# A change to a kernel

A Trainium2 kernel in raw Bass. Each change is traced through the code before it is run; then its result is given, and at the end why.

## The inputs

The reference program's inputs, by name, type and shape:

~~~text
x: float32 [625, 512]
src: int32 [20625]
dst: int32 [20625]
edge_type_4: int32 [20625]
edge_weight: float32 [20625]
L0_gnn_W_self: float32 [512, 512]
L0_gnn_b_self: float32 [512]
L0_gnn_W_rel: float32 [4, 512, 512]
L0_gnn_b_rel: float32 [4, 512]
L0_gnn_ln1_g: float32 [512]
L0_gnn_ln1_b: float32 [512]
L0_gnn_ln2_g: float32 [512]
L0_gnn_ln2_b: float32 [512]
L0_gnn_W_ffn1: float32 [512, 1024]
L0_gnn_b_ffn1: float32 [1024]
L0_gnn_W_ffn2: float32 [1024, 512]
L0_gnn_b_ffn2: float32 [512]
~~~

## The kernel

This version passes the check below. Parts that the changes do not touch are left out, as marked.

~~~python
from contextlib import ExitStack
import concourse.bass as bass
from concourse import mybir
F32 = mybir.dt.float32
F32R = mybir.dt.float32r
F16 = mybir.dt.float16
I32 = mybir.dt.int32
ALU = mybir.AluOpType
ACT = mybir.ActivationFunctionType
AX = mybir.AxisListType
P = 128
EPS = 1e-5
TO_INTEGER = 1.5 * 2.0 ** 23
def gnn_layer(nc, x, src, dst, etype, ew, W_self, b_self, W_rel, b_rel, ln1_g, ln1_b, ln2_g, ln2_b,
              W1, b1, W2, b2, out):
    N, D = x.shape
    E = src.shape[0]
    R = W_rel.shape[0]
    F = W1.shape[1]
    KD = D // P
    KF = F // P
    NT = 5
    TN = N // NT
    TP = TN + TN % 2
    TR = NT * R
    SPANS = [(0, TN - TN % 16), (TN - TN % 16, TN)]
    ROWS_IN = 16 * len(SPANS)
    EC = E // TN
    ES = 33
    EG = EC // ES
    EK = P
    EW = ES * (EG - 1) + EK
    assert EC * TN == E and EG * ES == EC
    BW = 25
    HB = TN // BW
    NB = NT * HB
    SW = 2
    SL = -(-BW // SW)
    NS = NB * SL
    SLOT_COLS = [(SW * j, min(BW, SW * (j + 1))) for j in range(SL)]
    GROUPS = [[0, 1, 2], [3, 4]]
    NG = len(GROUPS)
    LG = max(len(blocks) for blocks in GROUPS)
    ROW0 = R * N // 2
    K_STEP = SW + 2
    G_STEP = BW + 2
    FAR = 2000
    NF = 4
    assert ROW0 <= 1250 and G_STEP * TR <= 2048 and NS <= 512
    assert TN * NT == N and BW * HB == TN and TR * BW <= 512 and SW % 2 == 0
    SUMS = TN + 1
    OW = SUMS
    UC = 1024
    STAGES = 3
    WRING = 3
    RING = 2
    FG = [(0, 3 * TP), (3 * TP, 2 * TP)]
    UB = 6
    WARM = [10, 3, 2]
    SUM_ROWS = [0, 32, 64]
    BK = SUM_ROWS[-1] + TR
    base = nc.sbuf_base + (-nc.sbuf_base) % 64
    def sb(name, shape, dt, kb):
        return nc.alloc_sbuf_tensor_at(name, shape, dt, offset=base + int(kb * 1024))
# ... lines 65 to 69 left out
    AT = [[sb("AT0_hi", [P, TR, TN], F32R, 132), sb("AT0_lo", [P, TR, TN], F32R, 142)],
          [sb("AT1_hi", [P, TR, TN], F32R, 112), sb("AT1_lo", [P, TR, TN], F32R, 122)]]
    x1 = sb("x1", [P, NT, D], F32, 152)
    bself_bc = sb("bself_bc", [P, D], F32, 162)
    g1_bc = sb("g1_bc", [P, D], F32, 164)
# ... lines 75 to 86 left out
    ident = sb("ident", [P, P], F32, 202.5)
    ones = sb("ones", [P, P], F32, 203)
    small = sb("small", [P, 192], F32, 203.5)
    f_i32 = sb("f_i32", [P, 8], I32, 204.25)
# ... lines 91 to 95 left out
    DF = sb("DF", [P, NF, EW + EW % 2], F16, 64.25)
# ... lines 97 to 140 left out
    gkey = small[:, 129:130]
    vsum = small[:, 132:134]
    wmax = small[0:TN, 136:137]
    pow2 = small[:, 137:138]
    scale = small[:, 138:139]
    vdiff = small[:, 160:161]
    ps = nc.alloc_psum_tensor("ps", [P, 8, 512], F32)
    hT_all = hT[:, :, 0:4 * NT * TN].rearrange("p h (a k c m) -> p h a k c m", a=2, k=2, c=NT)
    ctx = ExitStack()
    with ctx:
        def sem(name):
            return ctx.enter_context(nc.semaphore(name))
# ... lines 153 to 155 left out
        tails = sem("tails")
        x_in = [sem(f"x_in{c}") for c in range(NT)]
        consts_in = sem("consts_in")
        brel_in = sem("brel_in")
# ... lines 160 to 176 left out
        picked = sem("picked")
        keyed = sem("keyed")
        w_pairs = sem("w_pairs")
        viol = sem("viol")
        vcnt = sem("vcnt")
        regs_in = sem("regs_in")
        xrstd = sem("xrstd")
# ... lines 184 to 192 left out
        self_ev = sem("self_ev")
        T_ps = sem("T_ps")
        T_a = sem("T_a")
        T_b = sem("T_b")
# ... lines 197 to 234 left out
        block = ctx.enter_context(nc.Block())
# ... lines 236 to 239 left out
        U_SELF = len(units)
        for r in range(R):
            for k in range(0, KD, 2):
                units.append((W_rel[r].rearrange("(k p) n -> p k n", p=P)[:, k:k + 2, :],
                              wring[:, len(units) % WRING, 0], wring[:, len(units) % WRING, 1]))
        U_REL = len(units)
        for k in range(KD):
            units.append((W1[k * P:(k + 1) * P, :], W1_hi[:, k, :], W1_lo[:, k, :]))
        U_W1 = len(units)
        for k in range(0, KF, 2):
            units.append((W2.rearrange("(k p) n -> p k n", p=P)[:, k:k + 2, :],
                          W2_hi[:, k:k + 2, :], W2_lo[:, k:k + 2, :]))
        NU = len(units)
        def stage_view(u):
            v = stage[u % STAGES][:, :]
            return v if U_REL <= u < U_W1 else v.rearrange("p (k n) -> p k n", k=2)
        def f32(ap):
            return ap.bitcast(F32)
        def group_of(n, g):
            return NG * n + g + 1
        def unit_read(engine, u):
            if u % 2 == 0:
                engine.wait_ge(unit_done, u // 2 + 1)
            elif u < U_SELF:
                engine.wait_ge(self_ps, NT)
            else:
                engine.wait_ge(T_ps, NT * ((u - U_SELF) // 2 + 1))
        LAST = [blocks[-1] for blocks in GROUPS]
        def block_used(engine, b):
            n, i = b // HB, b % HB
            if i in LAST:
                engine.wait_ge(A_ps, group_of(n, LAST.index(i)))
            else:
                engine.wait_ge(blk_used, (HB - NG) * n + i - len([j for j in LAST if j < i]) + 1)
        def A_banks(g):
            return ps[:, NT:NT + len(GROUPS[g]), :]
        def A_bank(i):
            return ps[:, NT + GROUPS[0 if i in GROUPS[0] else 1].index(i), :]
        def h_bank(c):
            return ps[:, NT + c % 2, :]
        def agg_bank(c):
            return ps[:, c % 2, :]
        DEG, TURN = ps[:, 2, :], ps[:, 3, :]
        WSUM = ps[:, 7, 511:512]
        COUNT = ps[:, 7, 504:506]
        F_ps, D_ps, WH_ps = ps[0:EK, NT, 0:NS], ps[0:EK, NT + 1, 0:NS], ps[0:EK, NT + 2, 0:NS]
        LH = (NS + 1) // 2
        WL_ps = [ps[0:EK, NT, NS:NS + LH], ps[0:EK, NT + 1, NS:NS + NS - LH]]
        def U_bank(i):
            return ps[:, [4, 5, 6, 7, 1, 0][i % UB], :]
        def ybank(c):
            return ps[:, [2, 3, 4][c % 3], :]
        @block.sync
        def _(sp):
            def load_x(c):
                for p0, p1 in SPANS:
                    sp.dma_start(x1[p0:p1, c, :], x[c * TN + p0:c * TN + p1, :]).then_inc(x_in[c], 16)
            def load(u):
                if u >= STAGES:
                    sp.wait_ge(w_lo, u - STAGES + 1)
                sp.dma_start(stage_view(u), units[u][0]).then_inc(stage_in[u % STAGES], 16)
            def sums_by_relation(c):
                sp.wait_ge(A_a, group_of(c, NG - 1))
                sp.wait_ge(A_b, group_of(c, NG - 1))
                if c >= 2:
                    sp.wait_ge(agg_ps, c - 1)
                for row, half in zip(SUM_ROWS, (0, 1, 0)):
                    sp.dma_start(f32(sums[row:row + TR, c % 2, :]),
                                 f32(AT[c % 2][half][SUMS:SUMS + 1, :, :])).then_inc(sums_in[c % 2], 16)
            for c in range(3):
                load_x(c)
            load(0)
            for c in range(3, NT):
                load_x(c)
            load(1)
            sp.wait_ge(tails, 1)
            for f, vec, signal in ((1, dst, dst_in), (3, ew.bitcast(I32), w_in), (0, src, src_in), (2, etype, src_in)):
                flat = vec.rearrange("(p e) -> p e", p=TN)
                sp.dma_start(raw[0:TN, f, 0:EC], flat).then_inc(signal, 16)
                sp.dma_start(raw[0:TN - 1, f, EC:EW], flat[1:TN, 0:EW - EC]).then_inc(signal, 16)
            load(2)
            for buf, vec in ((bself_bc, b_self), (g1_bc, ln1_g), (b1_bc, ln1_b)):
                row = vec.rearrange("(a d) -> a d", a=1)
                sp.dma_start(buf[:, :], row.broadcast_to([P, D])).then_inc(consts_in, 16)
            with nc.allow_non_contiguous_dma("bias by partition"):
                sp.dma_start(bf1, b1.rearrange("(f p) -> p f", p=P)).then_inc(consts_in, 16)
            sp.wait_ge(blk_iotas, 3)
            for row in SUM_ROWS:
                for r in range(R):
                    sp.dma_start(brel_raw[row + r * NT:row + (r + 1) * NT, :],
                                 b_rel[r:r + 1, :].broadcast_to([NT, D])).then_inc(brel_in, 16)
            for u in range(STAGES, U_REL):
                load(u)
            sums_by_relation(0)
            for u in range(U_REL, U_REL + STAGES):
                load(u)
            for c in range(1, NT):
                sums_by_relation(c)
            for u in range(U_REL + STAGES, NU):
                load(u)
            sp.wait_ge(agg_ps, NT)
            for c in range(NT):
                for p0, p1 in SPANS:
                    sp.dma_start(x_again[p0:p1, c, :], x[c * TN + p0:c * TN + p1, :]).then_inc(late_in, 16)
            for buf, vec in ((g2_bc, ln2_g), (b2_bc, ln2_b), (bf2_bc, b2)):
                row = vec.rearrange("(a d) -> a d", a=1)
                sp.dma_start(buf[:, :], row.broadcast_to([P, D])).then_inc(late_in, 16)
            for c in range(NT):
                sp.wait_ge(y_out, c + 1)
                for p0, p1 in SPANS:
                    sp.dma_start(out[c * TN + p0:c * TN + p1, :], ybuf[p0:p1, c % 2, :]).then_inc(out_done[c % 2], 16)
            for i in range(2):
                sp.wait_ge(out_done[i], ROWS_IN * len(range(i, NT, 2)))
        @block.gpsimd
        def _(pool):
            chain = [0]
            def link(ins):
                chain[0] += 1
                ins.then_inc(pchain, 1)
                pool.wait_ge(pchain, chain[0])
            g = nc.gpsimd
            g.memset(ones[:, :], 1.0).then_inc(blk_iotas, 1)
            g.memset(raw[:, 1, EC:EW], FAR)
            g.memset(raw[:, 0, EC:EW], 0)
            g.memset(raw[:, 2:4, EC:EW], 0).then_inc(tails, 1)
            g.memset(mhalf, -0.5)
            g.memset(f32(sums[:, :, :]), 0.0)
            link(g.memset(ident[:, :], 0.0))
            g.affine_select(out=ident[:, :], in_=ident[:, :], compare_op=ALU.not_equal, fill=1.0, base=0,
                            pattern=[[-1, P]], channel_multiplier=1).then_inc(blk_iotas, 1)
            g.memset(brel_raw[:, :], 0.0).then_inc(blk_iotas, 1)
            g.iota(slot_d[:, :], [[BW, NB], [SW, SL]], base=0, channel_multiplier=0,
                   allow_small_or_imprecise_dtypes=True).then_inc(iotas, 1)
            g.iota(iota_p[:, :], [[1, P]], base=-ROW0, channel_multiplier=0, allow_small_or_imprecise_dtypes=True)
            link(g.memset(wid[:, :], float(SW)))
            g.memset(wid[:, :].rearrange("p (b j) -> p b j", j=SL)[:, :, SL - 1:SL], float(SLOT_COLS[-1][1] - SLOT_COLS[-1][0]))
            link(g.memset(eqp[:, :, :, OW:P], 0.0))
            g.memset(eqp[:, :, :, SUMS:SUMS + 1], 1.0)
            link(g.memset(ghot[:, :], 0.0))
            g.memset(ghot[:, SUMS:SUMS + 1], 1.0)
            g.memset(zeros[:, :], 0.0)
            g.iota(iota_gen[:, :, :], [[G_STEP, TR], [1, BW]], base=0, channel_multiplier=0,
                   allow_small_or_imprecise_dtypes=True)
            g.iota(iota_q[:, :, :], [[K_STEP, TR], [1, SW]], base=0, channel_multiplier=0,
                   allow_small_or_imprecise_dtypes=True).then_inc(iotas, 1)
            pool.wait_ge(xmean, NT)
            link(g.tensor_scalar(var_e, mv[:, :, 1], EPS, None, ALU.add))
            g.tensor_tensor(rstd, var_e, mhalf, ALU.pow).then_inc(xrstd, 1)
            for c in range(NT):
                pool.wait_ge(ln1_v, c + 1)
                g.tensor_scalar(ve1[0:TN, c:c + 1], mv1[0:TN, c, 1:2], EPS, None, ALU.add).then_inc(ln1_s, 1)
                pool.wait_ge(ln1_s, c + 1)
                g.tensor_tensor(rs1[0:TN, c:c + 1], ve1[0:TN, c:c + 1], mhalf[0:TN, 0:1], ALU.pow).then_inc(ln1_r, 1)
            for c in range(NT):
                b = c % 2
                pool.wait_ge(ln2_v, c + 1)
                link(g.tensor_scalar(ve2[0:TN, b:b + 1], mv2[0:TN, b, 1:2], EPS, None, ALU.add))
                g.tensor_tensor(rs2[0:TN, b:b + 1], ve2[0:TN, b:b + 1], mhalf[0:TN, 0:1], ALU.pow).then_inc(ln2_r, 1)
        @block.scalar
        def _(act):
            a = nc.scalar
            def high_part(u):
                act.wait_ge(stage_in[u % STAGES], 16 * (u // STAGES + 1))
                if WRING <= u < U_REL:
                    unit_read(act, u - WRING)
                if u == U_REL:
                    act.wait_ge(A_ps, NT * NG)
                if u == U_W1:
                    act.wait_ge(agg_ps, NT)
                a.copy(units[u][1], stage_view(u)).then_inc(w_hi, 1)
            def h_of(c):
                act.wait_ge(xmean, c + 1)
                a.activation(x1[0:TN, c, :], x1[0:TN, c, :], ACT.Relu,
                             bias=nm[0:TN, c:c + 1]).then_inc(h_act, 1)
            def hT_high(c):
                act.wait_ge(hT_ps, c + 1)
                a.copy(hT_all[:, :, 0, :, c, :],
                       h_bank(c).rearrange("p (h k m) -> p h k m", h=2, k=2)[:, :, :, 0:TN]).then_inc(hT_a, 1)
            def T_high(r, s):
                act.wait_ge(T_ps, NT * r + s + 1)
                if r == 0 and s == 0:
                    act.wait_ge(xrstd, 1)
                a.mul(T_hi[0:TN, r, s, :], ps[0:TN, s, :], rstd[0:TN, s:s + 1]).then_inc(T_a, 1)
            def A_high(n, g):
                act.wait_ge(A_ps, group_of(n, g))
                if n == 1 and g == 0:
                    unit_read(act, U_REL - 2)
                if n >= 2 and g == 0:
                    act.wait_ge(agg_ps, n - 1)
                    act.wait_ge(sums_in[n % 2], 48 * (n // 2))
                i0, nb = GROUPS[g][0], len(GROUPS[g])
                a.copy(AT[n % 2][0][:, :, i0 * BW:(i0 + nb) * BW].rearrange("p q (i d) -> p i q d", i=nb),
                       A_banks(g)[:, :, 0:TR * BW].rearrange("p i (q d) -> p i q d", q=TR)).then_inc(A_a, 1)
            def turn_act(c):
                act.wait_ge(xT_ps, c + 1)
                a.copy(x1T_hi[:, :, c, 0:TN],
                       TURN.rearrange("p (k m) -> p k m", k=KD)[:, :, 0:TN]).then_inc(xT_a, 1)
            act.wait_ge(blk_iotas, 1)
            a.activation(nm1, ones[:, 0:1], ACT.Relu).then_inc(table_in, 1)
            h_of(0)
            h_of(1)
            hT_high(0)
            high_part(0)
            hT_high(1)
            h_of(2)
            h_of(3)
            hT_high(2)
            h_of(4)
            hT_high(3)
            hT_high(4)
            high_part(1)
            act.wait_ge(dst_in, 16 * 2)
            a.copy(DF[0:TN, 1, 0:EW], raw[0:TN, 1, :]).then_inc(dsts, 1)
            high_part(2)
            act.wait_ge(scale_in, 1)
            a.mul(DF[0:TN, 2, 0:EW], raw[0:TN, 3, :].bitcast(F32), scale[0:TN]).then_inc(w_high_in, 1)
            high_part(3)
            act.wait_ge(brel_in, 16 * len(SUM_ROWS) * R)
            a.copy(brel[0:BK, :], brel_raw[0:BK, :]).then_inc(brel_hi, 1)
            high_part(4)
            act.wait_ge(picked, 1)
            a.copy(pairs[0:EK, 2, :, :], WH_ps.unsqueeze(2).broadcast_to([EK, NS, 2])).then_inc(w_pairs, 1)
            for r in range(R):
                if 5 + 2 * r < U_REL:
# ... lines 464 to 488 left out
            for c0, n in FG:
                for f in range(KF):
                    if i == 1:
                        turn_act(3)
                    if i == 5:
                        turn_act(4)
                    act.wait_ge(U_ps, i + 1)
                    if i >= 2:
                        act.wait_ge(U_b, i - 1)
                    a.activation(u32[:, i % 2, 0:n], U_bank(i)[:, 0:n], ACT.Gelu,
                                 bias=bf1[:, f:f + 1]).then_inc(U_g, 1)
# ... lines 500 to 503 left out
        def _(dve):
            v = nc.vector
            chain = [0]
            def link(ins):
                chain[0] += 1
                ins.then_inc(dchain, 1)
                dve.wait_ge(dchain, chain[0])
            def low_part(u):
                dve.wait_ge(w_hi, u + 1)
                v.tensor_tensor(units[u][2], stage_view(u), f32(units[u][1]), ALU.subtract).then_inc(w_lo, 1)
            def row_stats(c):
                dve.wait_ge(x_in[c], ROWS_IN)
                return v.bn_stats(stats[0:TN, c, :], x1[0:TN, c, :])
            def row_mean(c):
                link(row_stats(c))
                link(v.bn_aggr(mv[0:TN, c, :], stats[0:TN, c, :]))
                v.tensor_scalar(nm[0:TN, c:c + 1], mv[0:TN, c, 0:1], -1.0, None, ALU.mult).then_inc(xmean, 1)
            def hT_low(c):
                dve.wait_ge(hT_a, c + 1)
                v.tensor_tensor(hT_all[:, :, 1, :, c, :],
                                h_bank(c).rearrange("p (h k m) -> p h k m", h=2, k=2)[:, :, :, 0:TN],
                                f32(hT_all[:, :, 0, :, c, :]), ALU.subtract).then_inc(hT_b, 1)
# ... lines 526 to 543 left out
            v.tensor_reduce(wmax, raw[0:TN, 3, 0:EC].bitcast(F32), AX.X, ALU.max,
                            apply_absolute_value=True).then_inc(wmax_in, 1)
            low_part(1)
            dve.wait_ge(iotas, 1)
# ... lines 548 to 561 left out
            def self_add(c):
                dve.wait_ge(self_ps, c + 1)
                v.tensor_tensor(x1[0:TN, c, :], ps[0:TN, c, :], x1[0:TN, c, :], ALU.add).then_inc(self_ev, 1)
            self_add(0)
            self_add(1)
# ... lines 567 to 573 left out
            low_part(3)
            v.memset(vsum, 0.0)
            link(v.tensor_tensor(order[0:TN, :], raw[0:TN, 1, 0:EC], raw[0:TN, 1, 1:EC + 1], ALU.is_gt))
            link(v.tensor_reduce(vsum[0:TN, 1:2], order[0:TN, :], AX.X, ALU.add))
            def by_two(ap):
                return ap.unsqueeze(2).broadcast_to([EK, NS, 2])
# ... lines 580 to 588 left out
            for half, s0, s1 in ((0, 0, LH), (1, LH, NS)):
                i = v.tensor_copy(pairs[0:EK, 3, s0:s1, :],
                                  WL_ps[half].unsqueeze(2).broadcast_to([EK, s1 - s0, 2]))
            i.then_inc(keyed, 1)
            def build(b):
                at, z = slice(SL * b, SL * (b + 1)), b % RING
                if b >= RING:
                    block_used(dve, b - RING)
                v.tensor_tensor(eqp[0:EK, z, :, 0:OW].rearrange("e s (n z) -> e s n z", z=2),
                                iota_p[0:EK, 0:OW].rearrange("e (n z) -> e n z", z=2).unsqueeze(1)
                                .broadcast_to([EK, SL, OW // 2, 2]),
                                pairs[0:EK, 0, at, :].unsqueeze(2).broadcast_to([EK, SL, OW // 2, 2]),
                                ALU.is_equal).then_inc(eq_in, 1)
                if b >= 1:
                    dve.wait_ge(blk_in, b)
                v.tensor_tensor(keq[0:EK, :, :, :], iota_q[0:EK, :, :].unsqueeze(1).broadcast_to([EK, SL, TR, SW]),
                                pairs[0:EK, 1, at, :].unsqueeze(2).broadcast_to([EK, SL, TR, SW]),
                                ALU.is_equal).then_inc(key_in, 1)
                dve.wait_ge(key_in, b + 1)
                for part in range(2):
                    i = v.tensor_tensor(kw[0:EK, z, part, :, :, :], keq[0:EK, :, :, :],
                                        pairs[0:EK, 2 + part, at, :].unsqueeze(2).broadcast_to([EK, SL, TR, SW]),
                                        ALU.mult)
                i.then_inc(blk_in, 1)
            def general_fields():
                v.tensor_copy(gfields[0:TN, 0, :], DF[0:TN, 0, 0:EC]).then_inc(gen_f, 1)
                dve.wait_ge(gen_f, 1)
                v.tensor_scalar(gfields[0:TN, 1, :], gfields[0:TN, 0, :], ROW0 - (TN - 1) / 2, 1.0 / TN,
                                ALU.add, ALU.mult).then_inc(gen_f, 1)
                dve.wait_ge(gen_f, 2)
                v.tensor_scalar(gfields[0:TN, 1, :], gfields[0:TN, 1, :], TO_INTEGER, -TO_INTEGER,
                                ALU.add, ALU.add).then_inc(gen_f, 1)
                dve.wait_ge(gen_f, 3)
                v.scalar_tensor_tensor(out=gfields[0:TN, 0, :], in0=gfields[0:TN, 1, :], scalar=float(-TN),
                                       in1=gfields[0:TN, 0, :], op0=ALU.mult, op1=ALU.add).then_inc(gen_f, 1)
                dve.wait_ge(gen_f, 4)
                v.tensor_scalar(gfields[0:TN, 1, :], gfields[0:TN, 1, :], float(G_STEP), None, ALU.mult)
                v.tensor_copy(gfields[0:TN, 2:4, :], DF[0:TN, 2:4, 0:EC])
                v.tensor_copy(gfields[0:TN, 4, :], DF[0:TN, 1, 0:EC]).then_inc(gen_f, 1)
                dve.wait_ge(gen_f, 5)
            def general(n, g):
                for i in GROUPS[g]:
                    b = HB * n + i
                    with dve.Fori(0, EC) as t:
                        v.tensor_copy(gslot[0:TN, :], gfields[0:TN, :, bass.ds(t, 1)].squeeze(2)).then_inc(gen_m, 1)
                        dve.wait_ge(gen_m, t * 5 + (b * EC * 5 + 1))
                        v.tensor_scalar(gkey[0:TN], gslot[0:TN, 4:5], float(b * BW), -1.0,
                                        ALU.subtract, ALU.max).then_inc(gen_m, 1)
                        dve.wait_ge(gen_m, t * 5 + (b * EC * 5 + 2))
                        v.tensor_scalar(gkey[0:TN], gkey[0:TN], float(BW), None, ALU.min).then_inc(gen_m, 1)
                        dve.wait_ge(gen_m, t * 5 + (b * EC * 5 + 3))
                        v.tensor_tensor(gkey[0:TN], gkey[0:TN], gslot[0:TN, 1:2], ALU.add).then_inc(gen_m, 1)
                        v.tensor_scalar(ghot[0:TN, 0:OW], iota_p[0:TN, 0:OW], gslot[0:TN, 0:1], None,
                                        ALU.is_equal).then_inc(gen_m, 1)
                        dve.wait_ge(gen_m, t * 5 + (b * EC * 5 + 5))
                        for part in range(2):
                            v.tensor_scalar(gw[0:TN, part, :], ghot[0:TN, :], gslot[0:TN, 2 + part:3 + part],
                                            None, ALU.mult)
                        v.tensor_scalar(gkeys[0:TN, :, :], iota_gen[0:TN, :, :], gkey[0:TN], None,
                                        ALU.is_equal).then_inc(gen_in, 1)
                        dve.wait_ge(gen_used, t + (b * EC + 1))
            def A_low(n, g):
                dve.wait_ge(A_a, group_of(n, g))
                if n == 1 and g == 0:
                    unit_read(dve, U_REL - 1)
                i0, nb = GROUPS[g][0], len(GROUPS[g])
                cols = slice(i0 * BW, (i0 + nb) * BW)
                hi, lo = AT[n % 2]
                v.tensor_tensor(lo[:, :, cols].rearrange("p q (i d) -> p i q d", i=nb),
                                A_banks(g)[:, :, 0:TR * BW].rearrange("p i (q d) -> p i q d", q=TR),
                                f32(hi[:, :, cols]).rearrange("p q (i d) -> p i q d", i=nb),
                                ALU.subtract).then_inc(A_b, 1)
            def T_low(r, s):
                dve.wait_ge(T_a, NT * r + s + 1)
                v.scalar_tensor_tensor(out=T_lo[0:TN, r, s, :], in0=ps[0:TN, s, :], scalar=rstd[0:TN, s:s + 1],
                                       in1=f32(T_hi[0:TN, r, s, :]), op0=ALU.mult,
                                       op1=ALU.subtract).then_inc(T_b, 1)
            def self_bias(c):
                dve.wait_ge(self_ev, c + 1)
                dve.wait_ge(consts_in, 16 * 4)
                dve.wait_ge(xrstd, 1)
                link(v.scalar_tensor_tensor(out=x1[0:TN, c, :], in0=x1[0:TN, c, :], scalar=rstd[0:TN, c:c + 1],
                                            in1=bself_bc[0:TN, :], op0=ALU.mult, op1=ALU.add))
            def ln1_sum(c):
                dve.wait_ge(deg_ps, c + 1)
                v.tensor_scalar(rdeg[0:TN, c:c + 1], DEG[0:TN, 0:1], scale[0:TN], None, ALU.max).then_inc(deg_m, 1)
                dve.wait_ge(deg_m, c + 1)
                v.reciprocal(rdeg[0:TN, c:c + 1], rdeg[0:TN, c:c + 1]).then_inc(deg_ev, 1)
                dve.wait_ge(agg_ps, c + 1)
                dve.wait_ge(deg_ev, c + 1)
                v.scalar_tensor_tensor(out=x1[0:TN, c, :], in0=agg_bank(c)[0:TN], scalar=rdeg[0:TN, c:c + 1],
                                       in1=x1[0:TN, c, :], op0=ALU.mult, op1=ALU.add).then_inc(agg_ev, 1)
            def ln1_stats(c):
                dve.wait_ge(agg_ev, c + 1)
                v.bn_stats(st1[0:TN], x1[0:TN, c, :]).then_inc(ln1_t, 1)
                dve.wait_ge(ln1_t, c + 1)
                v.bn_aggr(mv1[0:TN, c, :], st1[0:TN]).then_inc(ln1_v, 1)
            def ln1_apply(c):
                row = x1[0:TN, c, :]
                dve.wait_ge(ln1_v, c + 1)
                v.scalar_tensor_tensor(out=row, in0=row, scalar=mv1[0:TN, c, 0:1], in1=g1_bc[0:TN, :],
                                       op0=ALU.subtract, op1=ALU.mult).then_inc(ln1_c, 1)
                dve.wait_ge(ln1_c, c + 1)
                dve.wait_ge(ln1_r, c + 1)
                v.scalar_tensor_tensor(out=row, in0=row, scalar=rs1[0:TN, c:c + 1], in1=b1_bc[0:TN, :],
                                       op0=ALU.mult, op1=ALU.add).then_inc(x1_in, 1)
            def turn_low(c):
                dve.wait_ge(xT_a, c + 1)
                v.tensor_tensor(x1T_lo[:, :, c, 0:TN],
                                TURN.rearrange("p (k m) -> p k m", k=KD)[:, :, 0:TN],
                                f32(x1T_hi[:, :, c, 0:TN]), ALU.subtract).then_inc(xT_b, 1)
            dve.wait_ge(iotas, 2)
            dve.wait_ge(w_pairs, 1)
            dve.wait_ge(keyed, 1)
            build(0)
            link(v.tensor_tensor(inside[0:EK, :], drt[0:EK, :], wid[0:EK, :], ALU.is_lt))
            link(v.scalar_tensor_tensor(out=inside[0:EK, :], in0=drt[0:EK, :], scalar=0.0, in1=inside[0:EK, :],
                                        op0=ALU.is_ge, op1=ALU.mult))
            v.tensor_reduce(vsum[0:EK, 0:1], inside[0:EK, :], AX.X, ALU.add).then_inc(viol, 1)
            low_part(4)
            for t in range(NT):
                T_low(0, t)
            build(1)
            dve.wait_ge(vcnt, 1)
            link(v.tensor_scalar(vdiff, COUNT[:, 0:1], -1.0, float(E), ALU.mult, ALU.add))
            v.scalar_tensor_tensor(out=f_i32[:, 0:1], in0=vdiff, scalar=0.0, in1=COUNT[:, 1:2], op0=ALU.max,
                                   op1=ALU.add).then_inc(regs_in, 1)
            dve.wait_ge(brel_hi, 1)
            v.tensor_tensor(brel[SUM_ROWS[2]:BK, :], brel_raw[SUM_ROWS[2]:BK, :], f32(brel[SUM_ROWS[2]:BK, :]),
                            ALU.subtract).then_inc(brel_lo, 1)
            dve.wait_ge(regs_in, 1)
            flag = dve.value_load(f_i32[0:1, 0:1], min_val=0, max_val=1 << 20)
            def stages(general_path):
                def block(b):
                    n, i = b // HB, b % HB
                    if not general_path:
                        build(b)
                    elif i in LAST:
                        general(n, LAST.index(i))
                block(2)
                low_part(5)
                self_bias(0)
                block(3)
                low_part(6)
                A_low(0, 0)
                for t in range(NT):
                    T_low(1, t)
                block(4)
                low_part(7)
                self_bias(1)
                self_bias(2)
                block(5)
                low_part(8)
                A_low(0, 1)
                for t in range(NT):
                    T_low(2, t)
                block(6)
                low_part(9)
                self_bias(3)
                block(7)
                block(8)
                self_bias(4)
                for t in range(NT):
                    T_low(3, t)
                A_low(1, 0)
                block(9)
                block(10)
                A_low(1, 1)
                block(11)
                block(12)
                block(13)
                ln1_sum(0)
                A_low(2, 0)
                block(14)
                block(15)
                A_low(2, 1)
                ln1_stats(0)
                block(16)
                block(17)
                ln1_apply(0)
                block(18)
                ln1_sum(1)
                A_low(3, 0)
                block(19)
                block(20)
                A_low(3, 1)
                ln1_stats(1)
                block(21)
                turn_low(0)
                block(22)
                block(23)
                f32pad = [f32(t[:, :, :, TN:TP]) for t in (x1T_hi, x1T_lo)]
                v.memset(f32pad[0], 0.0)
                v.memset(f32pad[1], 0.0).then_inc(xpad, 1)
                ln1_sum(2)
                A_low(4, 0)
                block(24)
            links = chain[0]
            with dve.If(flag > 0):
                block_used(dve, 1)
                general_fields()
                stages(True)
            chain[0] = links
            with dve.Else():
                stages(False)
            ln1_apply(1)
            ln1_stats(2)
            A_low(4, 1)
            ln1_apply(2)
            ln1_sum(3)
            low_part(U_REL)
            turn_low(1)
            low_part(U_REL + 1)
            ln1_stats(3)
            low_part(U_REL + 2)
            ln1_apply(3)
            low_part(U_REL + 3)
            turn_low(2)
            def add_late_rows(c):
                dve.wait_ge(late_in, ROWS_IN * NT + 16 * 3)
                dve.wait_ge(xT_ps, c + 1)
                v.tensor_tensor(x_again[0:TN, c, :], x_again[0:TN, c, :], b2_bc[0:TN, :], ALU.add)
                v.tensor_tensor(x1[0:TN, c, :], x1[0:TN, c, :], bf2_bc[0:TN, :], ALU.add).then_inc(x1b, 1)
            ln1_sum(4)
            ln1_stats(4)
            turn_low(3)
            ln1_apply(4)
            i = 0
            for c0, n in FG:
                for f in range(KF):
                    if i == 5:
                        turn_low(4)
                    dve.wait_ge(U_g, i + 1)
                    uh = u_hi[:, f, :, :].rearrange("p c m -> p (c m)")[:, c0:c0 + n]
                    ul = u_lo[:, f, :, :].rearrange("p c m -> p (c m)")[:, c0:c0 + n]
                    v.tensor_copy(uh, u32[:, i % 2, 0:n]).then_inc(U_a, 1)
                    dve.wait_ge(U_a, i + 1)
                    v.tensor_tensor(ul, u32[:, i % 2, 0:n], f32(uh), ALU.subtract).then_inc(U_b, 1)
                    if 2 <= i <= KF // 2 + 1:
                        low_part(U_W1 + i - 2)
                    if i > KF and i <= KF + NT:
                        add_late_rows(i - KF - 1)
                    i += 1
            for c in range(NT):
                b = c % 2
                dve.wait_ge(Y_ps, c + 1)
                dve.wait_ge(x1b, c + 1)
                link(v.tensor_tensor(t2buf[0:TN, b, :], ybank(c)[0:TN], x1[0:TN, c, :], ALU.add))
                link(v.bn_stats(st2[0:TN, b, :], t2buf[0:TN, b, :]))
                v.bn_aggr(mv2[0:TN, b, :], st2[0:TN, b, :]).then_inc(ln2_v, 1)
                dve.wait_ge(ln2_v, c + 1)
                v.scalar_tensor_tensor(out=t2buf[0:TN, b, :], in0=t2buf[0:TN, b, :], scalar=mv2[0:TN, b, 0:1],
                                       in1=g2_bc[0:TN, :], op0=ALU.subtract, op1=ALU.mult).then_inc(y_g, 1)
# ... lines 842 to 848 left out
        def _(pe):
            def mm(o, l, r, start, stop=False):
                return nc.tensor.matmul(o, l, r, start=start, stop=stop, skip_group_check=True)
            def turn_h(c):
                pe.wait_ge(h_act, c + 1)
                if c >= 2:
                    pe.wait_ge(hT_b, c - 1)
                for k in range(KD):
                    i = nc.tensor.transpose(h_bank(c)[:, k * P:k * P + TN], x1[0:TN, c, k * P:(k + 1) * P],
                                            ident[0:TN, 0:TN])
                i.then_inc(hT_ps, 1)
            def product_hi(u, s):
# ... lines 861 to 869 left out
                for k in range(2):
                    mm(ps[0:TN, s, :], hT_all[:, half, 0, k, s, :], w[:, 0, k, :], half == 0 and k == 0)
                if u == 0:
                    pe.wait_ge(hT_b, s + 1)
                for k in range(2):
                    mm(ps[0:TN, s, :], hT_all[:, half, 1, k, s, :], w[:, 0, k, :], False)
            def product_lo(u, s):
                half, w = u % 2, wring[:, u % WRING, :, :, :]
                if s == 0:
                    pe.wait_ge(w_lo, u + 1)
                for k in range(2):
                    i = mm(ps[0:TN, s, :], hT_all[:, half, 0, k, s, :], w[:, 1, k, :], False, half == 1 and k == 1)
                return i
            def unit_product(u, s):
                product_hi(u, s)
                return product_lo(u, s)
            def dummies(n):
                for _ in range(n):
                    mm(ps[:, 7, 0:P], ones[:, :], ones[:, :], True, True)
            def build(b):
                i = b % HB
                if i in GROUPS[0]:
                    if b >= HB:
                        pe.wait_ge(A_b, group_of(b // HB - 1, NG - 1))
                else:
                    pe.wait_ge(A_b, group_of(b // HB, 0))
                pe.wait_ge(blk_in, b + 1)
                o = A_bank(i)[:, 0:TR * BW].rearrange("p (q d) -> p q d", q=TR)
                for j in range(SL):
                    lo, hi = SLOT_COLS[j]
                    for part in range(2):
                        last = mm(o[:, :, lo:hi], eqp[0:EK, b % RING, j, :], kw[0:EK, b % RING, part, j, :, 0:hi - lo],
                                  j == 0 and part == 0, j == SL - 1 and part == 1)
                if i in LAST:
                    last.then_inc(A_ps, 1)
                else:
                    last.then_inc(blk_used, 1)
            def general_tile(i, start):
                o = A_bank(i)[:, 0:TR * BW].rearrange("p (q d) -> p q d", q=TR)
                mm(o, gw[0:TN, 0, :], gkeys[0:TN, :, :], start)
                return mm(o, gw[0:TN, 1, :], gkeys[0:TN, :, :], False)
            def general(n, g):
                if (n, g) == (0, 1) or n >= 1:
                    pe.wait_ge(A_b, group_of(n, g) - 1)
                for i in GROUPS[g]:
                    b = HB * n + i
                    pe.wait_ge(gen_in, b * EC + 1)
                    general_tile(i, True).then_inc(gen_used, 1)
                    with pe.Fori(1, EC) as t:
                        pe.wait_ge(gen_in, t + (b * EC + 1))
                        general_tile(i, False).then_inc(gen_used, 1)
                mm(A_bank(GROUPS[g][-1])[0:64, 0:2], zeros[:, :], zeros[:, 0:2], False, True).then_inc(A_ps, 1)
            def turn_x1(c):
                pe.wait_ge(x1_in, c + 1)
                if c >= 1:
                    pe.wait_ge(xT_b, c)
                for k in range(KD):
                    i = nc.tensor.transpose(TURN[:, k * P:k * P + TN], x1[0:TN, c, k * P:(k + 1) * P],
                                            ident[0:TN, 0:TN])
                i.then_inc(xT_ps, 1)
            def aggregate_hi(c, pairs):
                o = agg_bank(c)[0:TN]
                for q in pairs:
# ... lines 933 to 939 left out
                    w = AT[c % 2][0][0:TN, q, :]
                    mm(o, w, T_hi[0:TN, r, s, :], q == 0)
                    mm(o, w, T_lo[0:TN, r, s, :], False)
            def aggregate_lo(c, pairs):
                o = agg_bank(c)[0:TN]
                for q in pairs:
                    r, s = q // NT, q % NT
                    if q == 0:
                        pe.wait_ge(A_b, group_of(c, NG - 1))
                    i = mm(o, AT[c % 2][1][0:TN, q, :], T_hi[0:TN, r, s, :], False, q == TR - 1)
                return i
            def biases(c):
                if c == 0:
                    pe.wait_ge(brel_lo, 1)
                pe.wait_ge(sums_in[c % 2], 48 * (c // 2 + 1))
                if c >= 1:
                    pe.wait_ge(deg_ev, c)
                w = sums[0:BK, c % 2, :]
                mm(agg_bank(c)[0:TN], w, brel[0:BK, :], False)
                mm(DEG[0:TN, 0:2], w, sum_ones[0:BK, :], True, True).then_inc(deg_ps, 1)
            def cols_of(t, k, c0, n):
                return t[:, k, :, :].rearrange("p c m -> p (c m)")[:, c0:c0 + n]
            pe.wait_ge(blk_iotas, 1)
            dummies(WARM[0])
            pe.wait_ge(blk_iotas, 2)
            turn_h(0)
            turn_h(1)
            dummies(WARM[1])
            product_hi(0, 0)
            turn_h(2)
            dummies(WARM[2])
            product_hi(0, 1)
            product_lo(0, 0)
            turn_h(3)
            product_lo(0, 1)
            unit_product(0, 2)
            turn_h(4)
            unit_product(0, 3)
            unit_product(0, 4).then_inc(unit_done, 1)
            unit_product(1, 0).then_inc(self_ps, 1)
            unit_product(1, 1).then_inc(self_ps, 1)
            pe.wait_ge(wmax_in, 1)
            mm(WSUM, ones[0:TN, :], wmax, True, True).then_inc(wsum_ps, 1)
            unit_product(1, 2).then_inc(self_ps, 1)
            unit_product(1, 3).then_inc(self_ps, 1)
            unit_product(1, 4).then_inc(self_ps, 1)
            def relation_half(u):
                for s in range(NT):
                    i = unit_product(u, s)
                    if u % 2:
                        i.then_inc(T_ps, 1)
                if u % 2 == 0:
                    i.then_inc(unit_done, 1)
            def pick(o, f, s0, s1):
                for g in range(EG):
                    i = mm(o, DF[0:TN, f, ES * g:ES * g + EK], chosen[0:TN, g, s0:s1], g == 0, g == EG - 1)
                return i
            for s in range(3):
                unit_product(2, s)
            pe.wait_ge(hT_b, NT)
            pe.wait_ge(choice, 1)
            pe.wait_ge(dsts, 1)
            pe.wait_ge(srcs, 1)
            pick(F_ps, 0, 0, NS)
            pick(D_ps, 1, 0, NS)
            pe.wait_ge(w_low_in, 1)
            pick(WH_ps, 2, 0, NS)
            pick(WL_ps[0], 3, 0, LH)
            pick(WL_ps[1], 3, LH, NS).then_inc(picked, 1)
            unit_product(2, 3)
            unit_product(2, 4).then_inc(unit_done, 1)
            relation_half(3)
            pe.wait_ge(keyed, 1)
            pe.wait_ge(w_pairs, 1)
            build(0)
            pe.wait_ge(viol, 1)
            mm(COUNT, ones[:, :], vsum, True, True).then_inc(vcnt, 1)
            relation_half(4)
            build(1)
            pe.wait_ge(regs_in, 1)
            flag = pe.value_load(f_i32[0:1, 0:1], min_val=0, max_val=1 << 20)
            def stages(general_path):
                def block(b):
                    n, i = b // HB, b % HB
                    if not general_path:
                        build(b)
                    elif i in LAST:
                        general(n, LAST.index(i))
                block(2)
                relation_half(5)
                block(3)
                relation_half(6)
                block(4)
                relation_half(7)
                block(5)
                relation_half(8)
                block(6)
                relation_half(9)
                block(7)
                for c in range(NT):
                    n = c + 1
                    aggregate_hi(c, range(0, 10))
                    if n < NT:
                        block(HB * n + 3)
                    aggregate_hi(c, range(10, 14))
                    if c == 2:
                        turn_x1(0)
                    if c == 4:
                        turn_x1(2)
                    if n < NT:
                        block(HB * n + 4)
                    aggregate_hi(c, range(14, TR))
                    biases(c)
                    if n + 1 < NT:
                        block(HB * (n + 1))
                    aggregate_lo(c, range(0, 7))
                    if n + 1 < NT:
                        block(HB * (n + 1) + 1)
                    aggregate_lo(c, range(7, 14))
                    if n + 1 < NT:
                        block(HB * (n + 1) + 2)
                    aggregate_lo(c, range(14, TR)).then_inc(agg_ps, 1)
                    if c == 3:
                        turn_x1(1)
            with pe.If(flag > 0):
                stages(True)
            with pe.Else():
                stages(False)
            pe.wait_ge(xT_b, 3)
            pe.wait_ge(w_lo, U_W1)
            pe.wait_ge(xpad, 1)
            i = 0
            for g in range(len(FG)):
                c0, n = FG[g]
                if g == 1:
                    pe.wait_ge(xT_b, NT)
                for f in range(KF):
                    if i == 1:
                        turn_x1(3)
                    if i == 5:
                        turn_x1(4)
                    if i == 4 or i == 5:
# ... lines 1082 to 1085 left out
                    for k in range(KD):
                        w = W1_hi[:, k, f * P:(f + 1) * P]
                        mm(o, w, cols_of(x1T_hi, k, c0, n), k == 0)
                        mm(o, w, cols_of(x1T_lo, k, c0, n), False)
                    for k in range(KD):
                        last = mm(o, W1_lo[:, k, f * P:(f + 1) * P], cols_of(x1T_hi, k, c0, n), False, k == KD - 1)
                    last.then_inc(U_ps, 1)
                    i += 1
            pe.wait_ge(w_lo, NU)
            for c in range(NT):
# ... lines 1096 to 1101 left out
                for f in range(KF):
                    uh, ul = u_hi[:, f, c, 0:TN], u_lo[:, f, c, 0:TN]
                    mm(o, uh, W2_hi[:, f, :], f == 0)
                    mm(o, ul, W2_hi[:, f, :], False)
                    last = mm(o, uh, W2_lo[:, f, :], False, f == KF - 1)
                last.then_inc(Y_ps, 1)
_INS = ["x", "src", "dst", "edge_type_4", "edge_weight", "L0_gnn_W_self", "L0_gnn_b_self", "L0_gnn_W_rel",
        "L0_gnn_b_rel", "L0_gnn_ln1_g", "L0_gnn_ln1_b", "L0_gnn_ln2_g", "L0_gnn_ln2_b", "L0_gnn_W_ffn1",
        "L0_gnn_b_ffn1", "L0_gnn_W_ffn2", "L0_gnn_b_ffn2"]
def kernel(**inputs):
# ... lines 1112 to 1116 left out
    for name in _INS:
        a = np.ascontiguousarray(inputs[name])
        arrays[f"in_{name}"] = a
        args.append(nc.dram_tensor(f"in_{name}", a.shape, mybir.dt.from_np(a.dtype), kind="ExternalInput").ap())
    shape = inputs["x"].shape
    args.append(nc.dram_tensor("out_0", shape, F32, kind="ExternalOutput").ap())
# ... lines 1123 to 1126 left out
~~~

## The check

Each version is built for the chip and then run in the instruction-level simulator with its race detector on. The run must end, and the outputs must be finite and agree with the reference within bounds. A version can fail by a data race, a semaphore race, a deadlock, NaN or inf, wrong values, a read of memory that it has not written, or a refusal by the build. The simulator fills memory that was never written with NaN and refuses most reads of bytes that still belong to an earlier tile.

## Change 1, to the kernel above

~~~diff
--- before.py
+++ after.py
@@ -292,8 +292,8 @@
         @block.sync
         def _(sp):
             def load_x(c):
-                for p0, p1 in SPANS:
-                    sp.dma_start(x1[p0:p1, c, :], x[c * TN + p0:c * TN + p1, :]).then_inc(x_in[c], 16)
+                p0, p1 = SPANS[0]
+                sp.dma_start(x1[p0:p1, c, :], x[c * TN + p0:c * TN + p1, :]).then_inc(x_in[c], 16)
             def load(u):
                 if u >= STAGES:
                     sp.wait_ge(w_lo, u - STAGES + 1)
@@ -398,6 +398,9 @@
         @block.scalar
         def _(act):
             a = nc.scalar
+            p0, p1 = SPANS[1]
+            for c in range(NT):
+                act.dma_start(x1[p0:p1, c, :], x[c * TN + p0:c * TN + p1, :]).then_inc(x_in[c], 16)
             def high_part(u):
                 act.wait_ge(stage_in[u % STAGES], 16 * (u // STAGES + 1))
                 if WRING <= u < U_REL:
@@ -698,17 +701,14 @@
                                 TURN.rearrange("p (k m) -> p k m", k=KD)[:, :, 0:TN],
                                 f32(x1T_hi[:, :, c, 0:TN]), ALU.subtract).then_inc(xT_b, 1)
             dve.wait_ge(iotas, 2)
-            dve.wait_ge(w_pairs, 1)
-            dve.wait_ge(keyed, 1)
-            build(0)
             link(v.tensor_tensor(inside[0:EK, :], drt[0:EK, :], wid[0:EK, :], ALU.is_lt))
             link(v.scalar_tensor_tensor(out=inside[0:EK, :], in0=drt[0:EK, :], scalar=0.0, in1=inside[0:EK, :],
                                         op0=ALU.is_ge, op1=ALU.mult))
             v.tensor_reduce(vsum[0:EK, 0:1], inside[0:EK, :], AX.X, ALU.add).then_inc(viol, 1)
+            dve.wait_ge(w_pairs, 1)
+            dve.wait_ge(keyed, 1)
+            build(0)
             low_part(4)
-            for t in range(NT):
-                T_low(0, t)
-            build(1)
             dve.wait_ge(vcnt, 1)
             link(v.tensor_scalar(vdiff, COUNT[:, 0:1], -1.0, float(E), ALU.mult, ALU.add))
             v.scalar_tensor_tensor(out=f_i32[:, 0:1], in0=vdiff, scalar=0.0, in1=COUNT[:, 1:2], op0=ALU.max,
@@ -716,6 +716,8 @@
             dve.wait_ge(brel_hi, 1)
             v.tensor_tensor(brel[SUM_ROWS[2]:BK, :], brel_raw[SUM_ROWS[2]:BK, :], f32(brel[SUM_ROWS[2]:BK, :]),
                             ALU.subtract).then_inc(brel_lo, 1)
+            for t in range(NT):
+                T_low(0, t)
             dve.wait_ge(regs_in, 1)
             flag = dve.value_load(f_i32[0:1, 0:1], min_val=0, max_val=1 << 20)
             def stages(general_path):
@@ -725,6 +727,7 @@
                         build(b)
                     elif i in LAST:
                         general(n, LAST.index(i))
+                block(1)
                 block(2)
                 low_part(5)
                 self_bias(0)
@@ -785,7 +788,7 @@
                 block(24)
             links = chain[0]
             with dve.If(flag > 0):
-                block_used(dve, 1)
+                block_used(dve, 0)
                 general_fields()
                 stages(True)
             chain[0] = links
@@ -1008,14 +1011,15 @@
             pick(WL_ps[1], 3, LH, NS).then_inc(picked, 1)
             unit_product(2, 3)
             unit_product(2, 4).then_inc(unit_done, 1)
-            relation_half(3)
+            for s in range(NT):
+                unit_product(3, s).then_inc(T_ps, 1)
+                if s == 3:
+                    pe.wait_ge(viol, 1)
+                    mm(COUNT, ones[:, :], vsum, True, True).then_inc(vcnt, 1)
             pe.wait_ge(keyed, 1)
             pe.wait_ge(w_pairs, 1)
             build(0)
-            pe.wait_ge(viol, 1)
-            mm(COUNT, ones[:, :], vsum, True, True).then_inc(vcnt, 1)
             relation_half(4)
-            build(1)
             pe.wait_ge(regs_in, 1)
             flag = pe.value_load(f_i32[0:1, 0:1], min_val=0, max_val=1 << 20)
             def stages(general_path):
@@ -1025,6 +1029,7 @@
                         build(b)
                     elif i in LAST:
                         general(n, LAST.index(i))
+                block(1)
                 block(2)
                 relation_half(5)
                 block(3)
~~~

### Trace

1. The diff in order:
   - `load_x` on SP now moves only `SPANS[0]` of x1 and adds 16 to `x_in[c]`.
   - ACT issues five DMAs for `SPANS[1]` of x1, 16 each on `x_in[c]`.
   - On DVE, the `inside`/`vsum`/`viol` group moves ahead of the `w_pairs` and `keyed` waits and `build(0)`. `T_low(0, t)` moves behind `brel_lo`, and `build(1)` moves into `stages`.
   - `block_used(dve, 1)` becomes `block_used(dve, 0)`.
   - On PE, `relation_half(3)` is written out with the COUNT matmul (PSUM bank 7) after s == 3. `build(1)` moves into `stages`.

2. Sizes. The constants fit TN = 125, NT = 5, HB = 5, R = 4 and TR = 20: ROW0 = 4*625/2 = 1250, and TR*BW = 500. SL = 13, NB = 25, NS = 325, LH = 163. SPANS is (0,112),(112,125), so ROWS_IN = 32.

3. Loads. Can `row_stats(c)` start on a half-loaded tile? It waits `x_in[c] >= 32`. SP adds 16 and ACT adds 16, each once, so 32 needs both full increments whichever lands first. The Trainium skill warns that a partial count of shared in-flight DMAs proves nothing, but here the wait is for the whole total and no later DMA adds to `x_in[c]`. The two DMAs write partitions 0–111 and 112–124, which are disjoint. An ACT-issued plain copy into SBUF is legal HWDGE. ACT's first write to x1 is in `h_of`, after `xmean`, which follows the wait for 32. This closes.

4. DVE `inside`. Its inputs are `drt` and `wid`. `wid` is covered by `dve.wait_ge(iotas, 2)`, whose second increment follows both memsets on Pool. `drt` is written in an omitted part, and whether a wait follows that write there is not visible; no claim rests on it. The in-place second step follows a `link`, and the reduce follows another `link`. `vsum[:,1:2]` was finished by an earlier `link`.

5. Deadlock in the new order? DVE reaches `viol` without needing unit 3 from PE. The pairs copies read WL_ps, whose `picked` precedes unit 3. PE runs unit 3 for s = 0..3, waits `viol`, issues COUNT and raises `vcnt`. T_ps still rises once per s, so its total is unchanged at 5 after the unit. DVE then does `build(0)` and `low_part(4)`, meets `vcnt`, writes `f_i32` and runs T_low. PE's unit 4 follows without any DVE wait on unit 4. The loop closes with no cycle in the printed lines; the waits inside `product_hi` are omitted.

6. Build blocks. DVE `build(1)` uses ring slot 1 with no `block_used`, since b < RING, and waits `blk_in >= 1`. PE `block(1)` waits `blk_in >= 2`. DVE `build(2)` waits `block_used(0)`: n = 0, i = 0, giving 3*0+0-0+1 = 1, which PE `build(0)` supplies. `build(3)` waits for 2, which PE `block(1)` supplies before its `block(2)`. A middle trip, b = 12, needs block 10: 6+0-0+1 = 7, one more than the six earlier non-last blocks. At the last, b = 24 waits block 22, which is in LAST, so it uses A_ps >= group_of(4,0) = 9. In the general path `block(1)` does nothing, because 1 is not in LAST, and `block_used(dve, 0)` asks for 1, matching the only block built before the branch. These counts agree.

7. PSUM bank of COUNT. `COUNT = ps[:, 7, 504:506]`. Which other accesses touch bank 7 around it? `WH_ps` is `ps[0:EK, NT + 2, 0:NS]`, which is bank 7, columns 0–324. ACT reads it: `act.wait_ge(picked, 1)`, then `a.copy(pairs[0:EK, 2, :, :], WH_ps...)`, then `w_pairs`. The bytes are disjoint, but the Trainium skill says TensorE writing and ScalarE reading one bank and quadrant collide even at disjoint columns, and that the hardware raises an error instead of arbitrating.

8. Is ACT's read ordered before the new COUNT? Before the change PE ran `pe.wait_ge(w_pairs, 1)`, then build(0), then COUNT, so the read had finished. Now `mm(COUNT, ones[:, :], vsum, True, True)` sits inside unit 3, and PE's `w_pairs` wait comes after it. The only wait directly on COUNT is `viol`. DVE raises `viol` before its own `dve.wait_ge(w_pairs, 1)`, so `viol` no longer carries ACT's read through that wait either.

9. Could another path order it? Unit 3 needs `high_part(3)` and `low_part(3)`, both issued before ACT's WH copy. ACT then still has the `brel_in` wait, the brel copy and `high_part(4)` ahead of that copy. `low_part(4)`, which depends on `high_part(4)`, follows `viol` on DVE and itself precedes the WH copy on ACT. `self_ps` and `picked` order the PE writes before ACT's read, not the read before COUNT. T_high(0, s) comes after the WH copy on ACT, but unit 3 is what T_high waits for. No printed edge runs from the WH_ps read to COUNT.

10. Would it overlap in time? DVE has the field arithmetic, the pairs copies, two compares and a reduce between `picked` and `viol`. ACT may start its copy promptly after `picked`, so it often finishes first. But ACT may be held by the brel DMAs or by stage loads for `high_part(4)`, and nothing bounds that delay. The overlap is possible, not certain.

11. Remaining bank 7 uses. DVE reads COUNT after `vcnt`, and by then it has also waited `w_pairs` ahead of `build(0)`, so it does not meet ACT's read. PE `build(2)` writes bank 7 after `regs_in`, which follows DVE's read. COUNT's start flag clears bank 7's written bits but not WH data, and no group is open there, so values survive. The open products of unit 3 lie in banks 0–4.

12. Weighing. Load counts, ring counts and the moved T_low all close on printed waits. The fault left is PE's COUNT write to bank 7 with no order against ACT's WH_ps read of the same bank. The forecast is a data race of the bank-conflict kind. Doubt remains because the bytes are disjoint and the usual timing separates the two accesses.

Verdict before the run: it fails with a data race (chance of passing: 36 in 100).

### Result

The version failed with a data race.

~~~text
PsumBankConflict: PSUM bank conflict (core 0): PE WRITE(ps) and the earlier Activation READ(ps) both use PSUM bank 7, partitions 0-31, and nothing orders them: the earlier instruction is Activation instruction #25 and engine PE is only synchronized with Activation instructions through #22.
Prior Instruction I-356 : ACT TensorCopy wait:S[picked]>=1 out=[dt.float16@pairs_67_set+1300:[[2600, 128], [1, 650]]] in=[dt.float32@ps_set+3584:[[4096, 128], [1, 325], [0, 2]]]  update:S[w_pairs]++1
Current Instruction I-2434 :  PE Matmult wait:S[viol]>=1 out=[dt.float32@ps_set+4088:[[4096, 128], [1, 2]]] in=[dt.float32@small_77_set+132:[[192, 128], [1, 2]], dt.float32@ones_76_set:[[128, 128], [1, 128]]] start_tensor_calc=True stop_tensor_calc=True tile_size=(128, 128) tile_position=(0, 0)  update:S[vcnt]++1
~~~

## Trying a fix

Steps 7 to 9 found it. The earlier access is ACT's `WH_ps` copy, Activation instruction #25 (I-356, updating `w_pairs`); the current one is the COUNT matmul I-2434, waiting only for `viol`. PE is synchronized with ACT through #22. The repair here puts `w_pairs` before COUNT.

~~~diff
--- before.py
+++ after.py
@@ -1015,4 +1015,5 @@
                 unit_product(3, s).then_inc(T_ps, 1)
                 if s == 3:
+                    pe.wait_ge(w_pairs, 1)
                     pe.wait_ge(viol, 1)
                     mm(COUNT, ones[:, :], vsum, True, True).then_inc(vcnt, 1)
~~~

`w_pairs` rises when ACT's bank 7 read completes, so COUNT then follows it in every quadrant. The new risk is a deadlock. ACT's printed path to that copy needs `picked`, the `brel` loads and `high_part(4)`, which uses `self_ps`; none needs unit 3. DVE reaches `viol` without unit 3 as well. COUNT keeps its place inside unit 3. The doubt left is a hidden fault in the moved `build(1)` or `T_low`, or in omitted waits. Chance of passing: 84 in 100.

The patched version passed the check.

The run confirms that the new wait clears the check; the patched version was not run on a chip. The patch cures the fault: COUNT now follows ACT's read of bank 7. It gives up the overlap of COUNT and the last product of unit 3 with that copy. PE's later `pe.wait_ge(w_pairs, 1)` is left redundant. COUNT could instead go behind that later wait, at the cost of its place in unit 3.

## Why change 1 failed

The deciding rule comes from the checker's message and the Trainium skill's PSUM page: two engines must be ordered per bank and quadrant, even at disjoint columns. Before the change, PE's own wait on the copy's semaphore stood ahead of COUNT, and the wait for `viol` carried the same order through DVE. By that page an overlap on a chip raises `PSUM_COLLISION` and can corrupt ACT's read; whether this timing overlaps was not run.

The trace in hindsight. The forecast was right, and by the real cause. Steps 7 and 8 decided it, and both hold.

Step 9 says that `low_part(4)` "itself precedes the WH copy on ACT", which is false. `low_part(4)` is a DVE instruction behind `build(0)` and `dve.wait_ge(w_pairs, 1)`, so it follows that copy; `high_part(4)` is what precedes it. Step 9 also says that `low_part(3)` is issued before the WH copy; it is a DVE instruction, and no printed line orders it against that copy, as the printed order covers only `high_part(3)`. The missing edge stands regardless.

Step 9's place for T_high rests on left-out lines, as do `drt`'s writer in step 4 and the waits in `product_hi` in step 5. Step 12's claim that the moved T_low closes on printed waits is too strong, since any wait that keeps unit 4 from overwriting banks T_low still reads would be in the left-out part of `product_hi`. Step 10's timing is a guess.

The result settles the doubt in step 12: disjoint bytes do not excuse the pair, and the checker asks for order, not overlap. The patched version passed, so the first fault hid no second one that the check finds.

To carry over. When a PSUM access is moved ahead of a semaphore wait, list every other engine's access to that bank and quadrant, disjoint columns included, and check that a wait still orders each; when the producer of the remaining wait moves too, check what that wait no longer implies.
